# A change to a kernel

A Trainium2 kernel in raw Bass. Each change is traced through the code before it is run; then its result is given, and at the end why.

## The inputs

The reference program's inputs, by name, type and shape:

~~~text
L0_attn_x: float32 [8, 1024, 256]
L0_attn_A: float32 [256, 16, 16]
L0_attn_Bm: float32 [256, 16]
L0_attn_Cm: float32 [256, 16]
L0_attn_Dm: float32 [256]
L0_attn_ln_w: float32 [256]
L0_attn_ln_b: float32 [256]
L0_attn_W_out: float32 [256, 256]
L0_attn_b_out: float32 [256]
L0_ffn_router_weight: float32 [8, 256]
L0_ffn_correction_bias: float32 [8]
L0_ffn_w_gate: float32 [8, 256, 128]
L0_ffn_w_up: float32 [8, 256, 128]
L0_ffn_w_down: float32 [8, 128, 256]
L0_ffn_sw_gate: float32 [256, 128]
L0_ffn_sw_up: float32 [256, 128]
L0_ffn_sw_down: float32 [128, 256]
L1_attn_w_qkv: float32 [768, 256]
L1_attn_w_o: float32 [256, 256]
L1_ffn_wg: float32 [256, 8]
L1_ffn_w1: float32 [8, 256, 1024]
L1_ffn_b1: float32 [8, 1024]
L1_ffn_w2: float32 [8, 1024, 256]
L1_ffn_b2: float32 [8, 256]
~~~

## The kernel

This version passes the check below. Parts that the changes do not touch are left out, as marked.

~~~python
import concourse.bass as bass
from concourse import mybir
from contextlib import ExitStack
class Steps:
    def __init__(self, eng, sem):
        self.eng, self.sem, self.n, self.trip, self.per, self.base, self.first = eng, sem, 0, None, 0, 0, 0
    def mark(self, ins):
        ins.then_inc(self.sem, 1)
        self.n += 1
    def value(self):
        return self.n if self.trip is None else self.trip * self.per + (self.n - self.first * self.per)
    def settle(self):
        self.eng.wait_ge(self.sem, self.value())
    def run(self, ins):
        self.mark(ins)
        self.settle()
    def enter(self, trip, per, first=0):
        self.trip, self.per, self.base, self.first = trip, per, self.n, first
# ... lines 19 to 24 left out
):
# ... lines 26 to 29 left out
    P = 128
    NB, S, D = x_in.shape
    TB = S // P
    NT = NB * TB
    N = NB * S
# ... lines 35 to 37 left out
    DK = D // P
    E, _, I = wg_in.shape
    H = w1_in.shape[2]
    HK = H // P
    EPS = 1e-5
    ROW = D + 3
    Q0 = 2 * NT + E
    CAP = 2 * N // E
    CT = CAP // P
    TRASH = Q0 * P
# ... lines 48 to 57 left out
    disp = nc.dram_tensor("dispatched", [TRASH + 2 * N, ROW], f32).ap()
# ... lines 59 to 63 left out
    with ctx:
        def sb(name, shape, dt=f32, c=ctx):
            return c.enter_context(nc.sbuf_tensor(name, shape, dt))
# ... lines 67 to 69 left out
        def sem(name):
            if name not in sems:
                sems[name] = ctx.enter_context(nc.semaphore(name))
            return sems[name]
# ... lines 74 to 88 left out
        gates = sb("gates", [P, NT, 2])
# ... lines 90 to 125 left out
        xn = sb("xn", [P, NT, ROW], f32, cX)
        cW = ExitStack()
        raws = [sb("wo_raw", [P, DK, D], f32, cW), sb("wv_raw", [P, DK, D], f32, cW)]
# ... lines 129 to 131 left out
        bo = sb("bo", [P, D], f32, cX)
# ... lines 133 to 141 left out
        cE1 = ExitStack()
        yl = sb("yl", [P, 2, 4, 2, D], f32, cE1)
# ... lines 144 to 155 left out
        rt = [sb(f"rt{i}", [P, NT, E], f32, cQ) for i in range(7)]
        mb = sb("mb", [P, NT, E], bf16, cQ)
        r1 = [sb(f"r1_{i}", [P, NT, 2], f32, cQ) for i in range(6)]
        iq = sb("iq", [P, Q0], f32, cQ)
        iq128 = sb("iq128", [P, Q0], f32, cQ)
        trq = sb("trq", [P, Q0], f32, cQ)
        nvq = sb("nvq", [P, Q0], f32, cQ)
        i64 = sb("i64", [P, NT], f32, cQ)
# ... lines 164 to 166 left out
        vst = sb("vst", [P, 2, P], f32, cS)
        hb = sb("hb", [P, 2, CG, NT], f32, cS)
# ... lines 169 to 175 stand in the diff
        er = sb("er", [P, 2, 4, ROW], f32, cM)
        eT = sb("eT", [P, 2, DK, P], f32, cM)
# ... lines 178 to 180 left out
        ey = sb("ey", [P, 2, 4, D], f32, cM)
        xr = sb("xr", [P, 4, D], f32, cM)
# ... lines 183 to 189 left out
        cE = ExitStack()
        xg = sb("xg", [P, 2, 4, D], f32, cE)
        pair = sb("pair", [P, 2, DK, 4 * P], f32, cE)
        xT4, gT4 = pair[:, 0, :, :], pair[:, 1, :, :]
        sl4 = sb("sl4", [P, 4 * P], f32, cE)
# ... lines 195 to 203 stand in the diff
        attr = sb("attr", [P, D], f32, cE)
        est = sb("est", [P, 4, 6], f32, cE)
        emv = sb("emv", [P, 4, 2], f32, cE)
        evar = sb("evar", [P, 4], f32, cE)
        erstd = sb("erstd", [P, 4], f32, cE)
        enb = sb("enb", [P, 4], f32, cE)
        lt1 = sb("lt1", [P, P], f32, cE)
        lg1 = sb("lg1", [P, NT, E], f32, cE)
        oh1 = sb("oh1", [P, 2, TB, E], f32, cE)
        qa = sb("qa", [P, 2, TB, E], f32, cE)
        keys = sb("keys", [P, 2, TB], f32, cE)
        tops = sb("tops", [P, 2, TB], f32, cE)
        pos = sb("pos", [P, 2, TB], f32, cE)
        fits = sb("fits", [P, 2, TB], f32, cE)
        place = sb("place", [P, 2, TB], f32, cE)
# ... lines 219 to 222 left out
        slot1 = sb("slot1", [P, NT, 2], u32, cE)
# ... lines 224 to 255 left out
        bank = [pb(f"bank{i}", [P, 512]) for i in range(8)]
# ... lines 257 to 305 left out
        while todo:
            chunk()
# ... lines 308 to 314 stand in the diff
        def _(sp):
            sp.dma_start(bcg[0:NG, :], Bm_in.rearrange("(g l) n -> g (l n)", l=CG)).then_inc(sem("state_in"), 16)
            sp.dma_start(bcg[NG:2 * NG, :], Cm_in.rearrange("(g l) n -> g (l n)", l=CG)).then_inc(sem("state_in"), 16)
            sp.dma_start(cb[:, :], cb_in.partition_broadcast(P)).then_inc(sem("cb_in"), 16)
            with nc.allow_non_contiguous_dma(reason="small"):
# ... lines 320 to 328 left out
                for j, v in enumerate((lnw_in, lnb_in)):
# ... lines 330 to 361 left out
                sp.wait_ge(sem("wT_ps"), 3)
                for k, wd in ((0, swg_in), (1, swu_in)):
                    sp.dma_start(sgu[:, :, k * I:(k + 1) * I], wd.rearrange("(k p) i -> p k i", p=P)).then_inc(sem("shared_in"), 16)
                sp.dma_start(sdn[:, :], swd_in).then_inc(sem("shared_in"), 16)
                sp.dma_start(bo[:, :], bout_in.partition_broadcast(P)).then_inc(sem("shared_in"), 16)
                with sp.Fori(1, Q0 // 8) as t:
                    for r in range(2):
# ... lines 369 to 371 left out
                        if r == 0:
                            sp.sem_inc(sem("xr_out"), 16)
                            sp.wait_ge(sem("xr_out"), t * 32 - 16)
                            sp.dma_start(xr[:, :, :], x_h[ds(t - 1, 1)].rearrange("o p t d -> p (o t) d")).then_inc(sem("xr_in"), 16)
                    sp.wait_ge(sem("xr_sum"), t)
                    sp.dma_start(xres[ds(t - 1, 1)].rearrange("o p t d -> p (o t) d"), xr[:, :, :]).then_inc(sem("xr_out"), 16)
# ... lines 378 to 380 left out
                sp.dma_start(wg1[:, :, 0:E], wgate_in.rearrange("(k p) e -> p k e", p=P)).then_inc(sem("wg1_in"), 16)
                def store(b):
                    sp.wait_ge(sem("att_add"), b + 1)
                    sp.dma_start(o_v[b], yb[:, b * TB:(b + 1) * TB, :]).then_inc(sem("residual_out"), 16)
                for n in range(2 * NB):
                    if n >= 2:
                        sp.wait_ge(sem("x1_sum"), n - 1)
                    sp.dma_start(xg[:, n % 2, :, :], xres[n]).then_inc(sem(f"xg_in{n % 2}"), 16)
                    sp.dma_start(yl[:, n % 2, :, :, :], y_h[n]).then_inc(sem(f"yl_in{n % 2}"), 16)
# ... lines 390 to 402 stand in the diff
                        sp.wait_ge(sem("f_idx"), n - 1)
                    sp.dma_start(fr[:, r, :, :], disp1[ds(n, 1)].rearrange("o p t c -> p (o t) c")).then_inc(sem(f"fr_in{r}"), 16)
# ... lines 405 to 410 left out
        def _(pool):
            nc.gpsimd.memset(rw[:, :, :], 0.0).then_inc(sem("zeroed"), 1)
            for j, (ap, v) in enumerate(((ident, 0.0), (tri, 1.0), (ones_b, 1.0), (mask8, 1.0), (half_neg, -0.5), (zeros, 0.0))):
# ... lines 414 to 432 left out
            nc.gpsimd.iota(xn[:, :, D:D + 1], [[2 * P, NT], [0, 1]], base=0, channel_multiplier=2, **io).then_inc(sem("consts"), 1)
            nc.gpsimd.memset(xn[:, :, D + 2:D + 3], 0.0).then_inc(sem("consts"), 1)
# ... lines 435 to 439 left out
            nc.gpsimd.iota(iq[:, :], [[1, Q0]], base=0, channel_multiplier=0, **io).then_inc(sem("iotas"), 1)
            nc.gpsimd.iota(iq128[:, :], [[P, Q0]], base=0, channel_multiplier=0, **io).then_inc(sem("iotas"), 1)
            nc.gpsimd.iota(trq[:, :], [[P, Q0]], base=2 * N, channel_multiplier=1, **io).then_inc(sem("iotas"), 1)
            nc.gpsimd.iota(pad_trash[:, :], [[P, E]], base=TRASH, channel_multiplier=1, **io).then_inc(sem("iotas"), 1)
            nc.gpsimd.iota(i64[:, :], [[P, NT]], base=0, channel_multiplier=0, **io).then_inc(sem("iotas"), 1)
# ... lines 445 to 447 left out
            pool.wait_ge(sem("filled0"), 16 * (Q0 // 2 - NT))
            for i in range(NT):
                for k in range(2):
                    nc.gpsimd.indirect_dma_start(disp, bass.IndirectOffsetOnAxis(ap=slot_u[:, i, k:k + 1], axis=0),
                                                 xn[:, i, :], None).then_inc(sem("dispatched0"), 16)
# ... lines 453 to 456 left out
            pool.wait_ge(sem("dispatched0"), 16 * (2 * NT + E))
            pool.sem_inc(sem("rows_stored"), 1)
            def results_out(t, norm):
                for r in range(2):
                    pool.wait_ge(sem("e_idxu"), t * 2 + (r + 1))
                    for a in range(4):
# ... lines 463 to 466 left out
                        pool.wait_ge(sem("ey"), t * 8 + (4 * r + a + 1))
                        pool.sem_inc(sem("pool_passed"), 1)
                        nc.gpsimd.indirect_dma_start(yexp, bass.IndirectOffsetOnAxis(ap=eidx[:, r, a, :], axis=0), ey[:, r, a, :], None).then_inc(sem(f"e_out{r}"), 16)
            results_out(0, False)
            with pool.Fori(1, Q0 // 8) as t:
                results_out(t, True)
            for r in range(2):
                pool.wait_ge(sem(f"e_out{r}"), 64 * (Q0 // 8))
# ... lines 475 to 477 left out
            for k in range(2):
                nc.gpsimd.iota(ff[:, k, :], [[P, NT]], base=TRASH + k * N, channel_multiplier=1, **io).then_inc(sem("consts1"), 1)
                nc.gpsimd.memset(sgn[:, k, :], 1.0 - 2.0 * k).then_inc(sem("consts1"), 1)
            nc.gpsimd.iota(t128[:, :, :], [[0, E], [P, CT]], base=0, channel_multiplier=1, **io).then_inc(sem("consts1"), 1)
            nc.gpsimd.memset(tq1[:, :], float(2 * N)).then_inc(sem("consts1"), 1)
            nc.gpsimd.iota(ef[:, 0:E * CT], [[1, E], [0, CT]], base=0, channel_multiplier=0, **io).then_inc(sem("consts1"), 1)
# ... lines 484 to 516 stand in the diff
            def split(k, e, r):
                hi, lo = ((w1h, w1l), (w2h, w2l))[k]
# ... lines 519 to 523 left out
                nc.gpsimd.tensor_tensor(lo[r][:, :, :].rearrange(fl), wr[:, :], hi[r][:, :, :].rearrange(fl), ALU.subtract).then_inc(sem("w_split"), 1)
# ... lines 525 to 528 left out
            def partial(e, jb):
# ... lines 530 to 535 left out
                elif jb >= 2:
# ... lines 537 to 541 left out
                for j in range(4):
                    nc.gpsimd.indirect_dma_start(fp[:, par, j, :], None, o_rows, bass.IndirectOffsetOnAxis(ap=idxu[:, par, j, :], axis=0),
                                                 bounds_check=N - 1, oob_is_err=False).then_inc(sem(f"fp_in{par}"), 16)
            def put2(e, jb):
                n, par = e * 4 + jb, jb % 2
                pool.wait_ge(sem("fy"), n + 1)
                pool.sem_inc(sem("pool_passed"), 1)
                for j in range(4):
# ... lines 550 to 556 stand in the diff
            pool.wait_ge(sem("residual_out"), 16 * NB)
            partial(0, 0)
# ... lines 559 to 586 left out
        def _(act):
# ... lines 588 to 590 left out
            for c in range(NG // 8):
                act.wait_ge(sem("at_ps"), c + 1)
                nc.scalar.activation(vb[:, 8 * c:8 * c + 8, P:], bank[3 + c % 2][:, :].rearrange("p (g m) -> p g m", g=8), ACT.Copy).then_inc(sem("at_bd"), 1)
            act.wait_ge(sem("bv_ps"), 2)
            nc.scalar.activation(vb[:, :, P - 1:P], bank[7][:, 2 * NG:3 * NG].unsqueeze(2), ACT.Copy).then_inc(sem("at_bd"), 1)
# ... lines 596 to 601 left out
            def store_turn(b, h):
# ... lines 603 to 606 left out
                nc.scalar.activation(xt[:, n % 4, :, :, :], view(0, "p (a c m) -> p a c m", a=2, c=DK), ACT.Copy).then_inc(sem("xt_ready0"), 1)
            def store_logits(b):
# ... lines 609 to 611 left out
                nc.scalar.activation(lt[:, :], bank[2][:, 0:2 * P], ACT.Copy).then_inc(sem("lt"), 1)
# ... lines 613 to 616 left out
            def store_chunk(n):
                lv, g, gr = chunks[n]
                m = 1 << lv
                if n == level(LV - 1)[0][0]:
                    act.wait_ge(sem("v_done"), n)
                    nc.scalar.activation(vv[:, :, m:P], vb[:, :, m:P], ACT.Copy).then_inc(sem("v_half"), 1)
                    nc.scalar.activation(vv[:, :, P:P + 1], bc[:, NG:2 * NG].unsqueeze(2), ACT.Copy).then_inc(sem("v_half"), 1)
# ... lines 624 to 631 left out
                nc.scalar.activation(vb[:, g:g + gr, P:], ps[:, :, m:], ACT.Copy).then_inc(sem("v_done"), 1)
# ... lines 633 to 643 left out
            for c in range(NG // 4):
                act.wait_ge(sem("kp_ps"), c + 1)
                nc.scalar.activation(kev[:, 4 * c:4 * c + 4, :], bank[3 + c % 2][0:CG, :].rearrange("p (g j) -> p g j", g=4), ACT.Copy).then_inc(sem("k_out"), 1)
            for c in range(NG // 4):
                act.wait_ge(sem("kp_ps"), NG // 4 + (c + 1))
                nc.scalar.activation(pt[:, 4 * c:4 * c + 4, :], bank[5 + c % 2][:, :].rearrange("p (g j) -> p g j", g=4), ACT.Copy).then_inc(sem("pt"), 1)
            act.wait_ge(sem("state_made"), 1)
            for c in range(NG // GC):
                act.wait_ge(sem("g_ps"), c + 1)
                odd = bank[3 + c % 4][:, :].rearrange("p (g t o) -> p g t o", g=GC, o=2)[:, :, :, 1]
                nc.scalar.activation(godd[:, GC * c:GC * c + GC, :], odd, ACT.Copy, scale=mask2[:, 1:2]).then_inc(sem("g_odd"), 1)
            act.wait_ge(sem("routed0"), 3)
            def copy_v(g, r):
# ... lines 657 to 659 left out
                nc.scalar.activation(vst[:, r:r + 1, :], vv[:, ds(g, 1), 0:P], ACT.Copy).then_inc(sem("vst"), 1)
            def store_y(g, r):
                act.wait_ge(sem("y_ps"), g + 1)
                act.sem_inc(sem("act_passed"), 1)
                nc.scalar.activation(yb[:, :, ds(g * CG, CG)], view(6 + r, "p (l i) -> p i l", l=CG), ACT.Copy).then_inc(sem("y_done"), 1)
# ... lines 665 to 673 left out
            def expert0(q, r, parts=(0, 1, 2)):
                if 0 in parts:
# ... lines 676 to 678 left out
                    nc.scalar.activation(eT[:, r, :, :], bank[r][:, 0:DK * P].rearrange("p (k m) -> p k m", k=DK), ACT.Copy).then_inc(sem("eT"), 1)
# ... lines 680 to 684 left out
                if 2 in parts and (not isinstance(q, int) or q >= 2):
# ... lines 686 to 688 left out
                    nc.scalar.activation(ehT[:, r, :], bank[4 + r][:, 0:P], ACT.Copy).then_inc(sem("ehT"), 1)
# ... lines 690 to 699 left out
            with act.Fori(2, Q0 // 8) as t:
# ... lines 701 to 704 left out
            expert0(Q0, Q0 % 2, (1, 2))
            expert0(Q0 + 1, (Q0 + 1) % 2, (2,))
            for a in range(4):
                z_norm(2 * NB - 1, a)
            def end_norm(n):
# ... lines 710 to 716 stand in the diff
                    act.wait_ge(sem("gu4_ps"), n)
                for k in range(DK):
                    nc.scalar.activation(xT4[:, k, :], bank[k][:, :], ACT.Copy).then_inc(sem("xT4"), 1)
            def end_gelu(n):
# ... lines 721 to 723 left out
                for k in range(DK):
                    nc.scalar.activation(gT4[:, k, :].rearrange("p (a m) -> p a m", a=4), view(k, "p (a m) -> p a m", a=4)[:, :, ::-1], ACT.Gelu,
                                         bias=cols[:, 2 + k:3 + k], scale=cols[:, k:k + 1]).then_inc(sem("gT4"), 1)
            def end_silu(n):
                act.wait_ge(sem("gu4_ps"), n + 1)
                if n:
                    act.wait_ge(sem("hT4"), n)
                nc.scalar.activation(sl4[:, :], bank[2][:, :], ACT.Silu).then_inc(sem("sl4"), 1)
            def end_nT(n, j):
# ... lines 733 to 735 left out
                for k in range(DK):
                    nc.scalar.activation(nT[:, j, k, :], bank[6][:, k * 2 * P:(k + 1) * 2 * P], ACT.Copy,
                                         accum_out=xsum[:, k, n // 2, 2 * (n % 2) + j:2 * (n % 2) + j + 1]).then_inc(sem("nT"), 1)
            def end_lt(n):
# ... lines 740 to 742 left out
                nc.scalar.activation(lt1[:, :], bank[7][:, 0:P], ACT.Copy).then_inc(sem("lt1"), 1)
            def end_lg(n):
                act.wait_ge(sem("lx1_ps"), n + 1)
# ... lines 746 to 755 stand in the diff
                    act.wait_ge(sem("att_add"), b)
                nc.scalar.activation(attr[:, :], bank[3][:, 0:D], ACT.Copy).then_inc(sem("attr"), 1)
            act.wait_ge(sem("cols_in"), 32)
            act.wait_ge(sem("ey_ps"), Q0)
# ... lines 760 to 762 left out
            for n in range(2 * NB):
                more = n + 1 < 2 * NB
                b = (n - 3) // 2
                if more:
# ... lines 767 to 790 left out
            for hi, raw, k in ((w1h0, w1_raw, 1), (w2h0, w2_raw, 2)):
                act.wait_ge(sem(f"w{k}_first"), 16)
                nc.scalar.activation(hi[:, :, :], raw[:, :, :], ACT.Copy).then_inc(sem("w_high"), 1)
# ... lines 794 to 796 left out
            def high(n):
                act.wait_ge(sem("fT_ps"), n + 1)
                act.wait_ge(sem("h_ps"), n * HK)
                for k in range(DK):
                    nc.scalar.activation(fTh[:, k, :], bank[k][:, :], ACT.Copy).then_inc(sem("fTh"), 1)
# ... lines 802 to 811 left out
            for k in range(DK):
                nc.scalar.activation(fTh[:, k, :], bank[k][:, :], ACT.Copy).then_inc(sem("fTh"), 1)
# ... lines 814 to 827 left out
        def _(pe):
            pe.wait_ge(sem("consts"), 9)
            def turn(b, h):
# ... lines 831 to 860 left out
            def double(n):
# ... lines 862 to 864 left out
                if before(n):
                    pe.wait_ge(sem("u_done"), sum(not u_on_act(i) for i in range(before(n))))
# ... lines 867 to 943 left out
            def out_pair(u, h2):
                t = u * 2 + h2
                for r in range(2):
# ... lines 947 to 950 left out
                    nc.tensor.matmul(bank[6 + r][:, :], vst[:, r, :], hb[:, r, :, :].rearrange("p l i -> p (l i)"),
                                     start=True, stop=False, skip_group_check=True)
                    pe.wait_ge(sem(f"th_in{2 * h2 + r}"), u * 16 + 16)
                    for l in range(CG):
                        last = nc.tensor.matmul(bank[6 + r][:, l * NT:(l + 1) * NT], th[:, 2 * h2 + r, l, :],
                                                xn[:, :, ds(t * 2 * CG + (r * CG + l), 1)].rearrange("p i o -> p (i o)"),
                                                start=False, stop=(l == CG - 1), skip_group_check=True)
                    last.then_inc(sem("y_ps"), 1)
            for h2 in range(2):
                out_pair(0, h2)
            with pe.Fori(1, NG // TR) as u:
# ... lines 962 to 975 stand in the diff
                def read(t, a):
                    pe.reg_load(regs[a + 3], tile_e[0:1, ds(t * 8 + a, 1)])
                def value(a):
                    return bass.RuntimeValue.of_register_unchecked(regs[a + 3], min_val=0, max_val=E - 1)
# ... lines 980 to 1003 left out
            def down0(q, r, e):
                pe.wait_ge(sem("ehT"), q + 1)
                if not isinstance(q, int) or q >= 2:
                    pe.wait_ge(sem("ey"), q - 1)
                nc.tensor.matmul(bank[6 + r][:, 0:D], ehT[:, r, :], wdn[:, ds(e, 1), :].rearrange("p o d -> p (o d)"),
                                 start=True, stop=True).then_inc(sem("ey_ps"), 1)
            def eight(t, first=False, last=False):
                regs, read_expert, expert_of = expert_registers("first_expert" if first else "end_expert" if last else "expert")
                if not first:
                    read_expert(t, -1)
                for a in range(8):
                    q = t * 8 + a
                    if not first or a >= 1:
                        up0(q - 1, (a + 1) % 2, expert_of(a - 1))
                    if a < 2 and not first:
# ... lines 1019 to 1021 left out
                        turn0(q + 1, (a + 1) % 8, (t + (a + 1) // 8) * 16 + 16)
                    if not first or a >= 2:
# ... lines 1024 to 1029 stand in the diff
                    pe.free_register(reg)
            turn0(0, 0, 16)
            eight(0, True)
            with pe.Fori(1, Q0 // 8 - 1) as t:
                eight(t)
            eight(Q0 // 8 - 1, last=True)
            regs, read_expert, expert_of = expert_registers("last_expert")
            for a in (-3, -2, -1):
                read_expert(Q0 // 8, a)
            up0(Q0 - 1, 1, expert_of(-1))
            back0(Q0 - 2, 0)
            down0(Q0 - 3, 1, expert_of(-3))
            back0(Q0 - 1, 1)
            down0(Q0 - 2, 0, expert_of(-2))
            down0(Q0 - 1, 1, expert_of(-1))
            for reg in regs:
                pe.free_register(reg)
            def end_xT(n):
                if n:
                    pe.wait_ge(sem("gT4"), n * 2)
# ... lines 1050 to 1060 left out
            def end_gu(n):
                pe.wait_ge(sem("xT4"), n * 2 + 2)
                if n:
                    pe.wait_ge(sem("hT4"), n)
# ... lines 1065 to 1071 left out
            def out_bank(a):
                return bank[4 + a // 2][:, (a % 2) * D:(a % 2 + 1) * D]
            def end_out(n):
                pe.wait_ge(sem("gT4"), n * 2 + 2)
# ... lines 1076 to 1093 stand in the diff
                    for a in range(2):
                        last = nc.tensor.transpose(bank[6][:, (2 * k + a) * P:(2 * k + a + 1) * P], xn[:, 4 * n + 2 * j + a, k * P:(k + 1) * P], ident[:, :])
                last.then_inc(sem("nT_ps"), 1)
            def end_logits(n):
# ... lines 1098 to 1108 stand in the diff
                                                start=(k == 0), stop=(k == DK - 1), tile_position=(0, t * QT), skip_group_check=True)
                last.then_inc(sem("lgT_ps"), 1)
            def end_lx(n):
                pe.wait_ge(sem("lt1"), n + 1)
                nc.tensor.transpose(bank[7][:, 3 * P:4 * P], lt1[:, :], ident[:, :]).then_inc(sem("lx1_ps"), 1)
            def end_ranks(u):
                nt = units[u][1]
                pe.wait_ge(sem("mb1"), u + 1)
                rk = bank[7][:, 0:2 * (nt + 1) * E].rearrange("p (k t e) -> p k t e", k=2, e=E)
                nc.tensor.matmul(rk[:, :, 0:nt, :], tri[:, :], mb1[:, :, 0:nt, :], start=True, stop=False, skip_group_check=True)
# ... lines 1119 to 1137 stand in the diff
            end_gu(0)
# ... lines 1139 to 1158 stand in the diff
                if more:
                    end_zT(n + 1)
                if n:
                    end_logits(n - 1)
                if more:
                    end_gu(n + 1)
                if n:
# ... lines 1166 to 1178 stand in the diff
                for k in range(DK):
                    for a in range(4):
                        last = nc.tensor.transpose(bank[k][:, a * P:(a + 1) * P], fr[:, r, a, k * P:(k + 1) * P], ident[:, :])
                last.then_inc(sem("fT_ps"), 1)
            def up2(e, n, r):
                pe.wait_ge(sem("w_split"), e * 4 + 2)
                pe.wait_ge(sem("fTl"), n * 2 + 4)
                for j in range(HK):
                    pe.wait_ge(sem("hf"), n * HK + (j + 1))
                    o, w = bank[2 + j % 2], j * P
                    first = True
                    for k in range(DK):
                        for wt, xx in ((w1h, fTh), (w1l, fTh), (w1h, fTl)):
                            last = nc.tensor.matmul(o[:, :], wt[r][:, k, w:w + P], xx[:, k, :], start=first, stop=(k == DK - 1 and xx is fTl))
                            first = False
# ... lines 1194 to 1222 left out
        def _(dve):
# ... lines 1224 to 1286 left out
            chosen, placed = [], []
# ... lines 1288 to 1463 left out
            for c in range(1, TB - 1):
                dve.wait_ge(sem("step_ps"), c)
                v.tensor_tensor(hs[:, :, :, c + 1], bank[5][:, 0:NG * NB].rearrange("p (g b) -> p g b", g=NG), gbt[:, :, :, c], ALU.add).then_inc(sem("states"), 1)
            dve.wait_ge(sem("states"), TB)
            def spread(t):
                for r in range(2):
                    if not isinstance(t, int):
                        dve.wait_ge(sem("y_ps"), t * 2 + (r - 1))
                    sh = [P, CG, NT]
                    v.tensor_tensor(hb[:, r, :, :], hs[:, ds(t * 2 + r, 1), :, :].rearrange("p o b t -> p o (b t)").broadcast_to(sh),
                                    mask8[:, :].unsqueeze(2).broadcast_to(sh), ALU.mult).then_inc(sem("hb"), 1)
# ... lines 1475 to 1482 stand in the diff
                z.run(v.tensor_tensor(idx[:, :], er[:, r, :, D + 1], ef[:, ds(u * 4, 4)], ALU.is_equal))
                z.run(v.tensor_tensor(idx[:, :], idx[:, :], er[:, r, :, D], ALU.add))
# ... lines 1485 to 1488 left out
            def expert0(q, a, t, parts=(0, 1)):
# ... lines 1490 to 1496 left out
                if 1 in parts and (loop or q >= 2):
# ... lines 1498 to 1505 left out
                    v.tensor_copy(ey[:, half, b % 4, :], bank[6 + r][:, 0:D]).then_inc(sem("ey"), 1)
            def z_norm(n, a):
                i = ds(n, 1)
# ... lines 1509 to 1515 stand in the diff
                    z.settle()
                    dve.sem_inc(sem("dve_passed"), 1)
                    for j in range(4):
                        z.mark(v.bn_aggr(zmv[:, j, :], zst[:, j, :]))
# ... lines 1520 to 1533 stand in the diff
            z.leave(Q0 // 8 - 1)
            for a in range(2):
                expert0(Q0 + a, a, Q0 // 8, (1,))
            y = st
            def stats(n):
                for a in range(4):
                    y.mark(v.bn_stats(est[:, a, :], yb[:, n * 4 + a, :]))
                y.settle()
                for a in range(4):
# ... lines 1543 to 1549 stand in the diff
                dve.wait_ge(sem("x1_rstd"), n + 1)
                y.run(v.scalar_tensor_tensor(out=enb[:, :], in0=emv[:, :, 0], scalar=-1.0, in1=erstd[:, :], op0=ALU.mult, op1=ALU.mult))
                dve.sem_inc(sem("x1_shift"), 1)
            def end_hidden(n):
                dve.wait_ge(sem("sl4"), n + 1)
# ... lines 1555 to 1569 stand in the diff
                    y.mark(v.tensor_tensor(yb[:, n * 4 + 2 * h:n * 4 + 2 * h + 2, :].rearrange("p a d -> p (a d)"),
                                           xg[:, n % 2, 2 * h:2 * h + 2, :].rearrange("p a d -> p (a d)"), bank[4 + h][:, :], ALU.add))
                y.settle()
                dve.sem_inc(sem("x1_sum"), 1)
            def end_tokens(b):
                dve.wait_ge(sem("nT"), 8 * b + 8)
                y.run(v.tensor_reduce(xtot[:, :], xsum[:, :, b, :], AX.X, ALU.add))
                dve.sem_inc(sem("xtot"), 1)
            def end_attention(b):
                dve.wait_ge(sem("attr"), b + 1)
                rows_ = yb[:, b * TB:(b + 1) * TB, :]
                v.tensor_tensor(rows_, rows_, attr[:, :].unsqueeze(1).broadcast_to([P, TB, D]), ALU.add).then_inc(sem("att_add"), 1)
            def be(ap, nt):
                return ap.unsqueeze(1).broadcast_to([P, nt, E])
            def bt(ap, nt):
# ... lines 1585 to 1592 left out
            def end_choose(u):
                t0, nt = units[u]
                tiles = slice(t0, t0 + nt)
                dve.wait_ge(sem("lg1"), (t0 + nt) // 4)
                m = lg1[:, tiles, :]
                pick(m, 0, nt)
                y.run(v.scalar_tensor_tensor(out=m, in0=oh1[:, 0, 0:nt, :], scalar=-BIG, in1=m, op0=ALU.mult, op1=ALU.add))
                pick(m, 1, nt)
                y.run(v.tensor_copy(mb1[:, :, 0:nt, :], oh1[:, :, 0:nt, :]))
                dve.sem_inc(sem("mb1"), 1)
                y.mark(v.tensor_tensor(xn[:, tiles, D + 2], tops[:, 1, 0:nt], tops[:, 0, 0:nt], ALU.subtract))
                y.run(v.tensor_scalar(xn[:, tiles, D + 1], keys[:, 1, 0:nt], -1.0, float(E), ALU.mult, ALU.add))
            def end_slots(u):
                t0, nt = units[u]
                tiles = slice(t0, t0 + nt)
                rk = bank[7][:, 0:2 * (nt + 1) * E].rearrange("p (k t e) -> p k t e", k=2, e=E)
                qs, oh, po, fi, pl, fs = (x[:, :, 0:nt] for x in (qa[:, :, :, :], oh1[:, :, :, :], pos[:, :, :], fits[:, :, :], place[:, :, :], firsts[:, :].unsqueeze(1)))
                dve.wait_ge(sem("rk_ps"), u + 1)
                y.run(v.tensor_tensor(qs, rk[:, :, 0:nt, :], carry[:, :, :].unsqueeze(2).broadcast_to([P, 2, nt, E]), ALU.add))
                y.run(v.tensor_tensor(carry[:, :, :], carry[:, :, :], rk[:, :, nt, :], ALU.add))
                dve.sem_inc(sem("rk_read"), 1)
                y.run(v.tensor_tensor(qs, qs, oh, ALU.mult))
                y.run(v.tensor_reduce(po, qs, AX.X, ALU.add))
                y.mark(v.tensor_tensor(qs[:, 0], oh[:, 1], be(carry[:, 0, :], nt), ALU.mult))
                y.run(v.tensor_scalar(fi[:, 0], po[:, 0], float(CAP), None, ALU.is_lt))
                y.mark(v.tensor_reduce(fs[:, 0], qs[:, 0], AX.X, ALU.add))
                y.run(v.tensor_tensor(po, po, sgn[:, :, 0:nt], ALU.mult))
                y.mark(v.scalar_tensor_tensor(out=fi[:, 1], in0=fs[:, 0], scalar=-float(CAP), in1=po[:, 1], op0=ALU.add, op1=ALU.is_lt))
                y.run(v.scalar_tensor_tensor(out=pl, in0=keys[:, :, 0:nt], scalar=-float(CAP), in1=kf[:, :, tiles], op0=ALU.mult, op1=ALU.add))
                y.run(v.tensor_tensor(pl, pl, po, ALU.add))
# ... lines 1623 to 1662 stand in the diff
            y.mark(v.tensor_scalar(c8[:, :], carry[:, 1, :], -1.0, float(CAP), ALU.mult, ALU.add))
            y.run(v.tensor_tensor(vq3, t128[:, :, :], carry[:, 0, :].unsqueeze(2).broadcast_to(ct8), ALU.is_lt))
            y.run(v.tensor_tensor(t128[:, :, :], t128[:, :, :], c8[:, :].unsqueeze(2).broadcast_to(ct8), ALU.is_ge))
            y.run(v.tensor_tensor(vq3, vq3, t128[:, :, :], ALU.max))
            y.run(v.tensor_tensor(t128[:, :, :], vq3, tq3, ALU.mult))
            y.run(v.tensor_tensor(tq3, tq3, t128[:, :, :], ALU.subtract))
            end_attention(NB - 1)
            for k, (hi, lo, raw) in enumerate(((w1h0, w1l0, w1_raw), (w2h0, w2l0, w2_raw))):
                dve.wait_ge(sem("w_high"), k + 1)
                v.tensor_tensor(lo[:, :, :], raw[:, :, :], hi[:, :, :], ALU.subtract).then_inc(sem("w_split"), 2)
# ... lines 1673 to 1676 left out
            def low(n, r, w, half):
                dve.wait_ge(sem("fTh"), n * 2 + 2)
                for k in range(DK):
                    v.tensor_tensor(fTl[:, k, :], bank[k][:, :], fTh[:, k, :], ALU.subtract).then_inc(sem("fTl"), 1)
# ... lines 1681 to 1690 left out
            def hidden(n):
                if not isinstance(n, int) or n >= 1:
                    dve.wait_ge(sem("f_ps"), n)
                for j in range(HK):
                    dve.wait_ge(sem("hf"), n * HK + (j + 3))
                    u.run(v.tensor_copy(hTh[:, j, :], hf[:, j % 2, :]))
                    v.tensor_tensor(hTl[:, j, :], hf[:, j % 2, :], hTh[:, j, :], ALU.subtract).then_inc(sem("h_lo"), 1)
# ... lines 1698 to 1720 left out
            first = (HK + 4 + 8)
# ... lines 1722 to 1755 left out
~~~

## The check

Each version is built for the chip and then run in the instruction-level simulator with its race detector on. The run must end, and the outputs must be finite and agree with the reference within bounds. A version can fail by a data race, a semaphore race, a deadlock, NaN or inf, wrong values, a read of memory that it has not written, or a refusal by the build. The simulator fills memory that was never written with NaN and refuses most reads of bytes that still belong to an earlier tile.

## Change 1, to the kernel above

~~~diff
--- before.py
+++ after.py
@@ -169,7 +169,7 @@
         raws.append(sb("wa_raw", [P, DK, D], f32, cS))
         cS.close()
         woT = sb("woT", [P, DK, D], f32, cE1)
-        wvT = sb("wvT", [P, DK, D], f32, cE1)
+        wM = sb("wM", [P, DK, D], f32, cE1)
         waT = sb("waT", [P, DK, D], f32, cE1)
         cM = ExitStack()
         wdn = sb("wdn", [P, E, D], f32, cM)
@@ -195,9 +195,6 @@
         hT4 = sb("hT4", [P, 4 * P], f32, cE)
         nT = sb("nT", [P, 2, DK, 2 * P], f32, cE)
         wg1 = sb("wg1", [P, DK, 32], f32, cE)
-        bo_r = sb("bo_r", [33, D], f32r, cE)
-        bo_h = sb("bo_h", [33, D], f32r, cE)
-        one_r = sb("one_r", [33, P], f32r, cE)
         xsum = sb("xsum", [P, DK, NB, TB // 2], f32, cE)
         xtot = sb("xtot", [P, DK], f32, cE)
         vrep = sb("vrep", [P, DK, P], f32, cE)
@@ -308,7 +305,14 @@
             plan.append(("route", 2, 0))
         def u_on_act(n):
             return alone <= n < shared
-        units = [(b * TB, TB) for b in range(NB - 1)] + [((NB - 1) * TB, TB // 2), ((NB - 1) * TB + TB // 2, TB // 2)]
+        whole = NB - 3
+        units = [(b * TB, TB) for b in range(whole)] + [(h * TB // 2, TB // 2) for h in range(2 * whole, 2 * NB)]
+        NU = len(units)
+        due = [(u, k, t0 + m) for u, (t0, nt) in enumerate(units) for k in (1, 0) for m in range(nt)]
+        def ending(step):
+            return [u for u, (t0, nt) in enumerate(units) if (t0 + nt) // 4 - 1 == step]
+        def placed(u, turn):
+            return sum(nt for t0, nt in units[turn:u + 1:2])
         block = ctx.enter_context(nc.Block())
         disp_fill = disp[0:TRASH, :].rearrange("(a p) c -> p a c", p=P)
         @block.sync
@@ -390,13 +394,15 @@
                     if n >= 6 and n % 2 == 0:
                         store((n - 6) // 2)
                     if n == 13:
-                        sp.wait_ge(sem("half_dispatched"), 16 * NT)
+                        sp.wait_ge(sem("half_dispatched"), 1)
                         sp.dma_start(w1_raw[:, :, :], w1_v[0]).then_inc(sem("w1_first"), 16)
                         sp.dma_start(w2_raw[:, :, :], w2_v[0]).then_inc(sem("w2_first"), 16)
                         sp.dma_start(b1c[:, :, :], b1_in.rearrange("e (k p) -> p e k", p=P)).then_inc(sem("b1_in"), 16)
                 for b in range(NB - 3, NB):
                     store(b)
-                sp.wait_ge(sem("dispatched1"), 16 * NT)
+                sp.wait_ge(sem("firsts1"), 16 * NT)
+                for turn in range(2):
+                    sp.wait_ge(sem(f"seconds{turn}"), 16 * placed(NU - 1, turn))
                 def rows(n, r, first):
                     if not first:
                         sp.wait_ge(sem("fT_ps"), n - 1)
@@ -484,33 +490,29 @@
             def pows(n):
                 pool.wait_ge(sem("x1_var"), n + 1)
                 nc.gpsimd.tensor_tensor(erstd[:, :], evar[:, :], half_neg[:, 0:4], ALU.pow).then_inc(sem("x1_rstd"), 1)
-            def put1(u, first, last):
-                if u < 0:
-                    return
-                t0, nt = units[u]
-                pool.wait_ge(sem("slot1"), u + 1)
-                pool.wait_ge(sem("n1"), (t0 + nt) // 4)
-                if first == 0 and u:
-                    late = t0 > NT // 2
-                    pool.wait_ge(sem("dispatched1" if late else "half_dispatched"), 16 * 2 * (t0 - late * (NT // 2)))
-                for m in range(first, last):
-                    i = t0 + m // 2
-                    nc.gpsimd.indirect_dma_start(disp, bass.IndirectOffsetOnAxis(ap=slot1[:, i, m % 2:m % 2 + 1], axis=0),
-                                                 xn[:, i, :], None).then_inc(sem("dispatched1" if t0 >= NT // 2 else "half_dispatched"), 16)
+            def put1(first, last):
+                for s_ in range(first, last):
+                    u, k, i = due[s_]
+                    t0, nt = units[u]
+                    if k == 1 and i == t0:
+                        pool.wait_ge(sem("slot1"), u + 1)
+                        pool.wait_ge(sem("n1"), (t0 + nt) // 2)
+                    if k == 0 and i == t0 and u:
+                        pool.wait_ge(sem(f"seconds{(u - 1) % 2}"), 16 * placed(u - 1, (u - 1) % 2))
+                    if k == 0 and i == t0 == NT // 2:
+                        pool.wait_ge(sem("firsts1"), 16 * i)
+                        pool.sem_inc(sem("half_dispatched"), 1)
+                    nc.gpsimd.indirect_dma_start(disp, bass.IndirectOffsetOnAxis(ap=slot1[:, i, k:k + 1], axis=0),
+                                                 xn[:, i, :], None).then_inc(sem(f"seconds{u % 2}" if k else "firsts1"), 16)
+            out = ready = 0
             for n in range(2 * NB):
-                if n % 2:
-                    put1((n - 5) // 2, 12, 16)
-                    if n == 2 * NB - 1:
-                        put1((n - 3) // 2, 0, 2)
-                    pows(n)
-                    put1((n - 3) // 2, 2 if n == 2 * NB - 1 else 0, 4)
-                else:
-                    put1((n - 4) // 2, 4, 8)
-                    pows(n)
-                    put1((n - 4) // 2, 8, 12)
-            put1(NB - 2, 4, 16)
-            put1(NB - 1, 0, TB)
-            put1(NB, 0, TB)
+                ready += sum(2 * units[u][1] for u in ending(n - 2))
+                early = min(ready, out + 2)
+                put1(out, early)
+                pows(n)
+                out = min(ready, early + 8)
+                put1(early, out)
+            put1(out, 2 * NT)
             def load_w(k, e, r):
                 src = (w1_v, w2_v)[k][ds(e, 1)].rearrange("o p k h -> p (o k) h")
                 pool.dma_start(wr[:, :].rearrange("p (k h) -> p k h", k=(DK, HK)[k]), src).then_inc(sem("wr_in"), 16)
@@ -550,7 +552,9 @@
                     nc.gpsimd.indirect_dma_start(o_rows, bass.IndirectOffsetOnAxis(ap=idxu[:, par, j, :], axis=0), fp[:, par, j, :], None,
                                                  bounds_check=N - 1, oob_is_err=False).then_inc(sem(f"f_out{par}"), 16)
             pool.wait_ge(sem("att_add"), NB)
-            pool.wait_ge(sem("dispatched1"), 16 * NT)
+            pool.wait_ge(sem("firsts1"), 16 * NT)
+            for turn in range(2):
+                pool.wait_ge(sem(f"seconds{turn}"), 16 * placed(NU - 1, turn))
             nc.gpsimd.memset(fp[:, :, :, :].rearrange("p a b d -> p (a b d)"), 0.0).then_inc(sem("fp_zero"), 1)
             load_b(0, 0)
             pool.wait_ge(sem("fp_zero"), 1)
@@ -710,7 +714,8 @@
                 act.wait_ge(sem("x1_shift"), n + 1)
                 for a in range(4):
                     last = nc.scalar.activation(xn[:, n * 4 + a, 0:D], yb[:, n * 4 + a, :], ACT.Identity, bias=enb[:, a:a + 1], scale=erstd[:, a:a + 1])
-                last.then_inc(sem("n1"), 1)
+                    if a % 2:
+                        last.then_inc(sem("n1"), 1)
             def end_xT(n):
                 act.wait_ge(sem("xT_ps"), n + 1)
                 if n:
@@ -746,10 +751,10 @@
                 nc.scalar.activation(lg1[:, 4 * n:4 * n + 4, :], bank[7][:, 3 * P:4 * P].rearrange("p (t e) -> p t e", t=4)[:, :, 0:E],
                                      ACT.Copy).then_inc(sem("lg1"), 1)
             def end_vrep(b):
-                act.wait_ge(sem("val_ps"), b + 1)
+                act.wait_ge(sem("xtot"), b + 1)
                 if b:
                     act.wait_ge(sem("att_ps"), b)
-                nc.scalar.activation(vrep[:, :, :], bank[2][:, 0:DK].unsqueeze(2).broadcast_to([P, DK, P]), ACT.Copy).then_inc(sem("vrep"), 1)
+                nc.scalar.activation(vrep[:, :, :], xtot[:, :].unsqueeze(2).broadcast_to([P, DK, P]), ACT.Copy).then_inc(sem("vrep"), 1)
             def end_attr(b):
                 act.wait_ge(sem("att_ps"), b + 1)
                 if b:
@@ -962,14 +967,20 @@
                 for h2 in range(2):
                     out_pair(u, h2)
             pe.wait_ge(sem("wraw_in"), 48)
-            for j in range(3):
+            for j in (2, 0):
                 for kd in range(DK):
                     for ko in range(DK):
                         last = nc.tensor.transpose(bank[j][:, kd * D + ko * P:kd * D + (ko + 1) * P],
                                                    raws[j][:, ko, kd * P:(kd + 1) * P], ident[:, :])
                 last.then_inc(sem("wT_ps"), 1)
-            pe.wait_ge(sem("wT"), 3)
             pe.wait_ge(sem("y_done"), NG)
+            pe.wait_ge(sem("wT"), 1)
+            for kd in range(DK):
+                for m in range(DK):
+                    last = nc.tensor.matmul(bank[7][:, kd * D:(kd + 1) * D], raws[1][:, m, kd * P:(kd + 1) * P], waT[:, m, :],
+                                            start=(m == 0), stop=(m == DK - 1), skip_group_check=True)
+            last.then_inc(sem("wT_ps"), 1)
+            pe.wait_ge(sem("wT"), 2)
             pe.wait_ge(sem("wgu_in"), 32)
             def expert_registers(name):
                 regs = [pe.alloc_register(f"{name}{i}") for i in range(3 + 8)]
@@ -1024,6 +1035,7 @@
                         back0(q - 2, a % 2)
                     if first and a == 3:
                         pe.wait_ge(sem("wdn_in"), 16)
+                        pe.wait_ge(sem("wT"), 3)
                     if not first or a >= 3:
                         down0(q - 3, (a + 1) % 2, expert_of(a - 3))
                 for reg in regs:
@@ -1076,18 +1088,15 @@
                 if n:
                     pe.wait_ge(sem("x1_sum"), n)
                 for a in range(4):
-                    if a % 2 == 0:
-                        nc.tensor.matmul(bank[4 + a // 2][:, :].rearrange("p (c d) -> p c d", c=2), one_r[:, :],
-                                         bo_r[:, :].unsqueeze(1).broadcast_to([33, 2, D]), start=True, stop=False, skip_group_check=True)
                     for k in range(DK):
-                        nc.tensor.matmul(out_bank(a), gT4[:, k, a * P:(a + 1) * P], woT[:, k, :], start=False, stop=False, skip_group_check=True)
+                        nc.tensor.matmul(out_bank(a), gT4[:, k, a * P:(a + 1) * P], woT[:, k, :], start=(k == 0), stop=False, skip_group_check=True)
             def end_shared(n):
                 pe.wait_ge(sem("hT4"), n + 1)
                 for a in range(4):
                     last = nc.tensor.matmul(out_bank(a), hT4[:, a * P:(a + 1) * P], sdn[:, :], start=False, stop=True, skip_group_check=True)
                 last.then_inc(sem("o_ps"), 1)
             def end_rows(n, j):
-                pe.wait_ge(sem("n1"), n + 1)
+                pe.wait_ge(sem("n1"), 2 * n + j + 1)
                 if n or j:
                     pe.wait_ge(sem("nT"), 4 * n + 2 * j)
                 for k in range(DK):
@@ -1098,11 +1107,10 @@
                 pe.wait_ge(sem("nT"), 4 * n + 4)
                 if n:
                     pe.wait_ge(sem("lg1"), n)
-                b = (n - 2) // 2
-                if n % 2 == 0 and b >= 0:
-                    pe.wait_ge(sem("rk_read"), b + 1)
-                if n == 2 * NB - 1:
-                    pe.wait_ge(sem("rk_read"), NB)
+                else:
+                    pe.wait_ge(sem("wg1_in"), 16)
+                for u in ending(n - 1):
+                    pe.wait_ge(sem("rk_read"), u + 1)
                 for k in range(DK):
                     for t in range(4):
                         last = nc.tensor.matmul(bank[7][t * QT:(t + 1) * QT, 0:P], wg1[:, k, :], nT[:, t // 2, k, (t % 2) * P:(t % 2 + 1) * P],
@@ -1119,19 +1127,12 @@
                 for d in range(1, nt + 1):
                     last = nc.tensor.matmul(rk[:, :, d:nt + 1, :], ones_b[:, :], mb1[:, :, 0:nt + 1 - d, :], start=False, stop=(d == nt), skip_group_check=True)
                 last.then_inc(sem("rk_ps"), 1)
-            def end_val(b):
-                pe.wait_ge(sem("xtot"), b + 1)
-                for m in range(DK):
-                    for k in range(DK):
-                        last = nc.tensor.matmul(bank[2][:, m:m + 1], wvT[:, k, m * P:(m + 1) * P], xtot[:, k:k + 1], start=(k == 0), stop=(k == DK - 1))
-                last.then_inc(sem("val_ps"), 1)
             def end_att(b):
                 pe.wait_ge(sem("vrep"), b + 1)
                 for k in range(DK):
-                    last = nc.tensor.matmul(bank[3][:, 0:D], vrep[:, k, :], waT[:, k, :], start=(k == 0), stop=(k == DK - 1))
+                    last = nc.tensor.matmul(bank[3][:, 0:D], vrep[:, k, :], wM[:, k, :], start=(k == 0), stop=(k == DK - 1))
                 last.then_inc(sem("att_ps"), 1)
             pe.wait_ge(sem("shared_in"), 64)
-            pe.wait_ge(sem("wg1_in"), 16)
             pe.wait_ge(sem("ey"), Q0)
             end_xT(0)
             end_zT(0)
@@ -1139,20 +1140,16 @@
             for n in range(2 * NB):
                 more = n + 1 < 2 * NB
                 b = (n - 3) // 2
-                if n == 0:
-                    pe.wait_ge(sem("bo_r"), 1)
                 end_out(n)
-                if n % 2 and b >= 0:
-                    pe.wait_ge(sem("hT4"), n + 1)
-                    end_val(b)
                 if more:
                     end_xT(n + 1)
-                if n % 2 and b >= 0:
-                    end_ranks(b)
+                for u in ending(n - 2):
+                    end_ranks(u)
                 if n:
                     end_rows(n - 1, 0)
                 end_shared(n)
                 if n % 2 and b >= 0:
+                    pe.wait_ge(sem("hT4"), n + 1)
                     end_att(b)
                 if n:
                     end_rows(n - 1, 1)
@@ -1166,13 +1163,12 @@
                     end_lx(n - 1)
             n = 2 * NB - 1
             end_rows(n, 0)
-            end_ranks(NB - 1)
+            end_ranks(NU - 2)
             end_rows(n, 1)
             end_logits(n)
             end_lx(n)
-            end_val(NB - 1)
+            end_ranks(NU - 1)
             end_att(NB - 1)
-            end_ranks(NB)
             def turn2(n, r, w):
                 pe.wait_ge(sem(f"fr_in{r}"), w)
                 pe.wait_ge(sem("fTl"), n * 2 + 2)
@@ -1475,8 +1471,8 @@
             spread(0)
             with dve.Fori(1, NG // 2) as t:
                 spread(t)
-            for j, w in enumerate((woT, wvT, waT)):
-                dve.wait_ge(sem("wT_ps"), j + 1)
+            for n, (w, j) in enumerate(((waT, 2), (woT, 0), (wM, 7))):
+                dve.wait_ge(sem("wT_ps"), n + 1)
                 v.tensor_copy(w[:, :, :].rearrange("p k d -> p (k d)"), bank[j][:, :]).then_inc(sem("wT"), 1)
             z = st
             def numbers(u, r, t):
@@ -1509,7 +1505,6 @@
                 if a == 0:
                     dve.wait_ge(sem("xr_in"), n * 16 + 16)
                     z.run(v.tensor_tensor(xr[:, :, :], xr[:, :, :], xn[:, ds(n * 4, 4), 0:D], ALU.add))
-                    dve.sem_inc(sem("xr_sum"), 1)
                 elif a < 5:
                     z.mark(v.bn_stats(zst[:, a - 1, :], yb[:, ds(n * 4 + (a - 1), 1), :].rearrange("p o d -> p (o d)")))
                 elif a == 5:
@@ -1520,14 +1515,18 @@
                     z.settle()
                     z.run(v.tensor_scalar(zvar[:, i, :], zmv[:, :, 1].unsqueeze(1), EPS, None, ALU.add))
                     dve.sem_inc(sem("z_var"), 1)
+                elif a == 6:
+                    z.run(v.tensor_tensor(xr[:, :, :], xr[:, :, :], bo[:, :].unsqueeze(1).broadcast_to([P, 4, D]), ALU.add))
+                    dve.sem_inc(sem("xr_sum"), 1)
                 elif a == 7:
                     dve.wait_ge(sem("z_rstd"), n + 1)
                     z.run(v.scalar_tensor_tensor(out=zshift[:, i, :], in0=zmv[:, :, 0].unsqueeze(1), scalar=-1.0, in1=zrstd[:, i, :], op0=ALU.mult, op1=ALU.mult))
                     dve.sem_inc(sem("z_shift"), 1)
             for q in range(8):
                 expert0(q, q, 0)
+            dve.wait_ge(sem("shared_in"), 64)
             with dve.Fori(1, Q0 // 8) as t:
-                z.enter(t, 19, 1)
+                z.enter(t, 20, 1)
                 for a in range(8):
                     expert0(t * 8 + a, a, t)
                     z_norm(t - 1, a)
@@ -1543,7 +1542,7 @@
                     y.mark(v.bn_aggr(emv[:, a, :], est[:, a, :]))
                 y.settle()
                 if n:
-                    dve.wait_ge(sem("n1"), n)
+                    dve.wait_ge(sem("n1"), 2 * n)
                 y.run(v.tensor_scalar(evar[:, :], emv[:, :, 1], EPS, None, ALU.add))
                 dve.sem_inc(sem("x1_var"), 1)
             def shift(n):
@@ -1555,15 +1554,15 @@
                 if n:
                     dve.wait_ge(sem("o_ps"), n)
                 v.tensor_tensor(hT4[:, :], sl4[:, :], bank[3][:, :], ALU.mult).then_inc(sem("hT4"), 1)
-            def end_experts(n):
+            def end_experts(n, k):
                 r = n % 2
-                dve.wait_ge(sem(f"xg_in{r}"), n // 2 * 16 + 16)
-                dve.wait_ge(sem(f"yl_in{r}"), n // 2 * 16 + 16)
-                for k in range(2):
-                    for a in range(4):
-                        y.mark(v.scalar_tensor_tensor(out=xg[:, r, a, :], in0=yl[:, r, a, k, :], scalar=gates[:, n * 4 + a, k:k + 1],
-                                                      in1=xg[:, r, a, :], op0=ALU.mult, op1=ALU.add))
-                    y.settle()
+                if k == 0:
+                    dve.wait_ge(sem(f"xg_in{r}"), n // 2 * 16 + 16)
+                    dve.wait_ge(sem(f"yl_in{r}"), n // 2 * 16 + 16)
+                for a in range(4):
+                    y.mark(v.scalar_tensor_tensor(out=xg[:, r, a, :], in0=yl[:, r, a, k, :], scalar=gates[:, n * 4 + a, k:k + 1],
+                                                  in1=xg[:, r, a, :], op0=ALU.mult, op1=ALU.add))
+                y.settle()
             def end_sum(n):
                 dve.wait_ge(sem("o_ps"), n + 1)
                 for h in range(2):
@@ -1623,40 +1622,37 @@
                 y.run(v.tensor_tensor(pl, pl, fi, ALU.mult))
                 y.run(v.tensor_tensor(slot1[:, tiles, :].rearrange("p t k -> p k t"), pl, ff[:, :, tiles], ALU.add))
                 dve.sem_inc(sem("slot1"), 1)
+            dve.wait_ge(sem("ey"), Q0)
             dve.wait_ge(sem("consts1"), 9)
-            dve.wait_ge(sem("ey"), Q0)
             y.mark(v.tensor_scalar(kf[:, 0, :], ff[:, 0, :], -1.0, float(E * CAP), ALU.mult, ALU.add))
             y.mark(v.tensor_scalar(kf[:, 1, :], ff[:, 1, :], -1.0, float(E * CAP + CAP - 1), ALU.mult, ALU.add))
-            dve.wait_ge(sem("shared_in"), 64)
-            y.run(v.memset(hT4[0:33, 0:D], 0.0))
-            y.run(v.tensor_copy(bo_r[:, :], hT4[0:33, 0:D]))
-            y.mark(v.tensor_copy(bo_r[0:1, :], bo[0:1, :]))
-            y.run(v.tensor_copy(bo_h[:, :], bo[0:33, :]))
-            y.run(v.tensor_tensor(bo_r[32:33, :], bo[32:33, :], bo_h[32:33, :], ALU.subtract))
-            y.run(v.memset(hT4[0:33, 0:P], 1.0))
-            y.run(v.tensor_copy(one_r[:, :], hT4[0:33, 0:P]))
-            dve.sem_inc(sem("bo_r"), 1)
+            end_hidden(0)
+            for k in range(2):
+                end_experts(0, k)
             for n in range(2 * NB):
+                more = n + 1 < 2 * NB
                 b = (n - 3) // 2
-                end_hidden(n)
-                end_experts(n)
-                if n % 2 and b >= 0:
-                    end_slots(b)
+                for u in ending(n - 2):
+                    end_slots(u)
                 end_sum(n)
                 stats(n)
                 if n % 2 == 0 and n:
                     end_tokens(n // 2 - 1)
+                if more:
+                    end_experts(n + 1, 0)
                 shift(n)
-                if n == 2 * NB - 1:
-                    end_choose(NB - 1)
-                    end_slots(NB - 1)
-                if n % 2 and b >= 0:
+                if more and n % 2 and b >= 0:
                     end_attention(b)
-                if n % 2 == 0 and n:
-                    end_choose(n // 2 - 1)
+                if more:
+                    end_experts(n + 1, 1)
+                    end_hidden(n + 1)
+                for u in ending(n - 1):
+                    end_choose(u)
+            end_slots(NU - 2)
+            end_attention(NB - 2)
             end_tokens(NB - 1)
-            end_choose(NB)
-            end_slots(NB)
+            end_choose(NU - 1)
+            end_slots(NU - 1)
             tq3 = tq1[:, :].rearrange("p (e t) -> p e t", e=E)
             vq3 = vq1[:, :].rearrange("p (e t) -> p e t", e=E)
             ct8 = [P, E, CT]
~~~

### Trace

1. Hunks in order.
   - `wvT` becomes `wM`, same shape.
   - `bo_r`, `bo_h` and `one_r` are dropped.
   - `units` is redefined; `due`, `ending` and `placed` are new. The last units become half size.
   - SP waits use `half_dispatched` 1, `firsts1` and `seconds0/1`.
   - Pool `put1` is rewritten over `due`, and its final waits change.
   - ACT posts `n1` twice per group. `end_vrep` reads `xtot` from SBUF instead of bank 2.
   - PE transposes j = 2, 0, then multiplies `raws[1]` by `waT` into bank 7. A `wT` 3 wait precedes the first `down0`.
   - `end_out` loses the bias matmul and takes `start=(k == 0)`, banks 4 and 5.
   - `end_rows`, `end_logits`, `end_val`, `end_att` and the PE main loop are reordered.
   - DVE copies weights in a new order and adds `bo` to `xr` at a == 6, with 20 steps per trip. Its end loop is reordered.

2. Sizes. SP stores b at even n >= 6, then `range(NB - 3, NB)`. Covering every b once gives NB = 8, so 2*NB = 16. With `xres[n]` holding 4 tiles, TB = 8 and NT = 64. The DVE loop must cover n = 0..15 through `z_norm(t - 1, a)`, so Q0//8 = 17, Q0 = 136 and E = 8. The bank views `kd * D` with two chunks give D = 256 and DK = 2.

3. Is `wM` the right product? The old form was val[m] = sum over k of wvT[k,m]·xtot[k], then val·waT. `raws[1][:, m, kd*P:(kd+1)*P]` as lhsT has rows m and columns k. The result is sum over m of wv[m,k]·waT[m,d], chunk kd in columns kd*D. This equals the old composite. The second start, for kd = 1, clears the bits of kd = 0, but that group is already finished, and clearing bits keeps the data. Correct values.

4. Ordering of that product. `waT` is copied after `wT_ps` 1, posted by the j = 2 transposes, and PE waits `wT` 1. Bank 7's last reader, ACT, is covered by `y_done` NG. DVE copies bank 7 after `wT_ps` 3. `down0(0)` uses bank 6 and `down0(1)` uses bank 7, both after `wT` 3. Banks 0 and 2 are covered by `wT` 2. SP overwrites the raw weights with `sgu`, `sdn` and `bo` only after `wT_ps` 3, which includes the read of `raws[1]`. Closed.

5. Does `z.enter(t, 20, 1)` count properly? The a == 6 branch adds one `z.run`, so 19 + 1 = 20. `bo` arrives under `shared_in` 64, which is four DMAs of 16, and DVE waits for that before the loop. `xr_sum` moves behind the `bo` add, after its settle, so SP's store of `xr` follows. Bias is added once per row. Closed.

6. Units. whole = 5. Units 0-4 hold 8 tiles and end at steps 1, 3, 5, 7, 9. Units 5-10 hold 4 tiles and end at steps 10..15, so NU = 11. PE runs `end_ranks` for `ending(n - 2)`: n = 3 gives u0, n = 11 gives u4, n = 12 gives u5, n = 15 gives u8. Then `NU - 2` = 9 and `NU - 1` = 10. DVE `end_choose` for `ending(n - 1)` gives u9 at n = 15, then slots 9, choose 10, slots 10. The orders match.

7. Bank 7 at the end phase. `end_logits(n - 1)` in iteration n waits `rk_read` for `ending(n - 2)`, exactly the ranks just issued. `end_ranks` waits `mb1`, whose choose waited `lg1`, so ACT has finished its bank 7 reads. At the end, `end_logits(15)` waits for u9. Could a cycle form at n = 12? `end_slots(5)` needs `rk_ps` 6, posted by PE before logits(11), and `mb1` 6 came at DVE's n = 11. No cycle.

8. Could `xtot` be overwritten under ACT? `end_tokens(b)` runs at n = 2b+2. `end_attention(b)` at n = 2b+3 waits `attr`, which follows `vrep`, and tokens(b+1) comes at 2b+4. At the tail, attention(6) precedes tokens(7). Closed. `end_att` at n writes bank 3 after waiting `hT4` n + 1, the reader of that bank.

9. Pool semaphores. The first-choice wait for u asks for `placed(u-1, ...)`. Unit u+1, the next of that parity, has issued nothing yet, so the count is the exact total. At i = 32 (u = 4), `firsts1` waits 16*32 = 512 with exactly 32 issued. All xn tiles below 32 were also read by seconds 0-3, already waited. Seconds of unit u are tested against `carry` including unit u, so they do not collide with firsts of u. Firsts of u+1 may overwrite them and wait first. `n1` of (t0+nt)//2 matches two posts per four tiles. SP's wait at n = 13 is met: `ready` is 80 at n = 11 and entry 72 opens the gate. Closed.

10. `end_out`, n = 0. `out_bank(0)` is bank 4 columns 0:256 and `out_bank(1)` is bank 4 columns 256:512, on all 128 partitions. Issue order:
    - a = 0, k = 0, start: bank 4's bits cleared, columns 0:256 set.
    - a = 0, k = 1: adds.
    - a = 1, k = 0, start: what does it clear?
    - a = 1, k = 1: adds on columns 256:512.

    The Trainium skill's PSUM page says a first matmul clears the written bits of the whole 2 KiB bank over the quadrants written, not only its own columns. So after a = 1 starts, columns 0:256 keep their data with clear bits.

11. Are those columns still open? Both k matmuls pass `stop=False`, and `end_shared(n)` then issues `nc.tensor.matmul(out_bank(a), hT4..., sdn..., start=False, stop=True)`. For a = 0 the bits are clear, so the product replaces the gT·woT sum. For a = 1 they are set and it adds. Bank 5 behaves the same: a = 2 loses its sum and a = 3 keeps it. Between them PE runs `end_xT`, `end_ranks` and `end_rows`, writing other banks, and nothing restores the bits. The removed bias matmul had one start over the full 512 columns, with every later matmul `start=False`; that prevented this. `skip_group_check=True` keeps a group check from refusing it.

12. Consequence. `end_sum` adds bank 4 and bank 5 to `xg`. Tiles a = 0 and a = 2 of every group, half of all rows, lack the mixer output. Everything stays finite, and statistics, routing and outputs follow the wrong residual. This occurs on every schedule, since PE order fixes it.

13. Weighing. The product into bank 7, the half units, the two-parity counters and the `xr` bias add all close. The certain fault is the second start in a bank whose first group is still open. No race, hang or refusal was found ahead of it. The forecast is finite but wrong values; the remaining doubt is whether the simulator's clear covers the whole bank.

Verdict before the run: it gives wrong values (chance of passing: 13 in 100).

### Result

The version deadlocked.

~~~text
DeadlockException: Deadlock detected!
simulate(): machine quiescent with 7 timeline(s) still parked — deadlock:
  Core 0: DVE waits for PE, PE waits for SP, SP waits for DVE.
  The program has branches, so an instruction said to be still to come may never run.
  Core 0: DVE is stuck at I-12291 (TensorCopy, kernel.py:1502): ey_ps (Sem209) is 12 and must be >= 13. PE I-6649 (Matmult, kernel.py:1019) adds 1 on each pass of its loop, and PE is stuck in that loop at I-6918; 18 more instructions would add to it.
  Core 0: PE is stuck at I-6918 (EventSemaphore, just before kernel.py:999): er_in0 (Sem123) is 32 and must be >= 48. SP I-167 (DMACopy, kernel.py:375) adds 16 on each pass of its loop, and SP is stuck in that loop at I-191.
  Core 0: SP is stuck at I-191 (DMACopy, kernel.py:381): xr_sum (Sem132) is 0 and must be >= 1. DVE I-12296 (EventSemaphore, just before kernel.py:1492) would add 1, but comes 3 instructions after I-12291, where DVE is stuck.
  Core 0: PL is stuck at I-856 (EventSemaphore, just before kernel.py:475): ey (Sem162) is 12 and must be >= 13. DVE I-12104 (TensorCopy, kernel.py:1502) adds 1 on each pass of its loop, and DVE is stuck in that loop at I-12291; 9 more instructions would add to it.
  Core 0: ACT is stuck at I-2790 (EventSemaphore, just before kernel.py:693): ehT_ps (Sem206) is 13 and must be >= 14. PE I-6638 (Matmult, kernel.py:1014) adds 1 on each pass of its loop, and PE is stuck in that loop at I-6918; 17 more instructions would add to it.
~~~

## Trying a fix

Step 5 closed the `xr_sum` move too early. In trip t = 1, DVE (`ey_ps` 12, needs 13) is in `expert0(14, 6, 1)`, before `z_norm(0, 6)`, which now holds the `xr_sum` post. The thirteenth `ey_ps` is `down0(12)`, at a = 7 of PE's `eight(1)`, behind `turn0(16)`, which needs `er_in0` 48. PE sees 32; SP's next trip supplies the rest, but SP's first trip waits for `xr_sum` 1. The change moved that post across this ring. The post must precede `expert0(14)`; branch a == 0 has both operands, posted there before, and keeps 20 steps per trip. Steps 10 to 12 also hold: `end_out` starts a second group in a bank whose first is open, so only even a may start.

~~~diff
--- before.py
+++ after.py
@@ -1090,5 +1090,5 @@
                 for a in range(4):
                     for k in range(DK):
-                        nc.tensor.matmul(out_bank(a), gT4[:, k, a * P:(a + 1) * P], woT[:, k, :], start=(k == 0), stop=False, skip_group_check=True)
+                        nc.tensor.matmul(out_bank(a), gT4[:, k, a * P:(a + 1) * P], woT[:, k, :], start=(k == 0 and a % 2 == 0), stop=False, skip_group_check=True)
             def end_shared(n):
                 pe.wait_ge(sem("hT4"), n + 1)
@@ -1506,4 +1506,6 @@
                     dve.wait_ge(sem("xr_in"), n * 16 + 16)
                     z.run(v.tensor_tensor(xr[:, :, :], xr[:, :, :], xn[:, ds(n * 4, 4), 0:D], ALU.add))
+                    z.run(v.tensor_tensor(xr[:, :, :], xr[:, :, :], bo[:, :].unsqueeze(1).broadcast_to([P, 4, D]), ALU.add))
+                    dve.sem_inc(sem("xr_sum"), 1)
                 elif a < 5:
                     z.mark(v.bn_stats(zst[:, a - 1, :], yb[:, ds(n * 4 + (a - 1), 1), :].rearrange("p o d -> p (o d)")))
@@ -1516,7 +1518,4 @@
                     z.run(v.tensor_scalar(zvar[:, i, :], zmv[:, :, 1].unsqueeze(1), EPS, None, ALU.add))
                     dve.sem_inc(sem("z_var"), 1)
-                elif a == 6:
-                    z.run(v.tensor_tensor(xr[:, :, :], xr[:, :, :], bo[:, :].unsqueeze(1).broadcast_to([P, 4, D]), ALU.add))
-                    dve.sem_inc(sem("xr_sum"), 1)
                 elif a == 7:
                     dve.wait_ge(sem("z_rstd"), n + 1)
~~~

With the bias added at a == 0, `xr_sum` is posted before `expert0(14)`, so SP can store and go on to the loads that PE awaits. The first add settles before the second, and the trip count stays 20. In `end_out`, odd a finds its bits clear and overwrites, while the even group stays open for `end_shared`. The end phase has not yet run; the main risk is a wait there against ACT's order in left-out lines. Chance of passing: 77 in 100.

The patched version failed with a data race.

~~~text
RaceCondition: Single-core race (core 0)
WRITE(carry) without proper synchronization with prior op READ(xr) that updates xr_out to 512, but this WRITE only waited on xr_out >= 496. The prior op is SDMA packets on HWDGE queue of SP (qSPDynamicHW) engines 0,1,2,3,4,5,6,7,8,9,10,11,12,13,14,15 (#128 on engine 0).
Prior Instruction I-191 :  SP DMACopy wait:S[xr_sum]>=R[SP_SP___fori_148_i_snap_151] out=[dt.float32@x_and_norm_set:R[SP_tmp_178][[1024, 128], [1, 1024]], R64[SP_bcreg1_lo:SP_bcreg1_hi]] in=[dt.float32@xr_set:[[1024, 128], [1, 1024]], R64[SP_bcreg1_lo:SP_bcreg1_hi]] queue=qSPDynamicHW mode=Copy oob_is_err=True cce_op=AluOpType.bypass single_packet=False ant_dge_precooked=True  update:S[xr_out]+=16
Current Instruction I-887 :  PL Memset out=[dt.float32@carry_set:[[16, 128], [1, 16]]] mode=Const constant=0  update:S[consts1]++1
~~~

### A second try, on top of the first

The deadlock is gone, and a race that it hid now shows. Pool's memset of `carry` writes bytes that SP's copy I-191 from `xr` to `xres` still reads: that copy brings `xr_out` to 512, while Pool is ordered only behind 496. The loop has Q0 // 8 - 1 = 16 trips, each adding 16 by `sem_inc` and 16 by the store, so 512 is the last store's completion. The printed tail of Pool waits only for `e_out0` and `e_out1`, which do not imply that store. Likely trigger: dropping `bo_r`, `bo_h` and `one_r` moved the later tiles of `cE`, `carry` among them, onto `xr`. Pool must wait for all 512 before its tail writes; a wait there covers every `consts1` tile, and DVE waits for `consts1`.

~~~diff
--- before.py
+++ after.py
@@ -477,4 +477,5 @@
             with pool.Fori(1, Q0 // 8) as t:
                 results_out(t, True)
+            pool.wait_ge(sem("xr_out"), 32 * (Q0 // 8 - 1))
             for r in range(2):
                 pool.wait_ge(sem(f"e_out{r}"), 64 * (Q0 // 8))
~~~

The wait for 512 counts every increment of `xr_out`, so the last read of `xr` is over before `carry` and the other constants are written. SP's last store depends on loads and on DVE's `xr_sum`, none of which needs Pool's tail, so no new ring is seen. The remaining risk is another tile that the dropped ones moved, onto bytes a left-out line still reads, or a wait of the end phase. The wait itself is safe. Chance of passing: 70 in 100.

The patched version passed the check.

The pass confirms the three mends together: the early `xr_sum`, the single start per bank and the wait on `xr_out`. None was tested alone, and the patched version was not run on a chip. The patch cures the faults; Pool's constants give up any overlap with the last `xr` store. "Pool must wait" is too strong: separate bytes would also do. The layout trigger rested on left-out lines.

## Why change 1 failed

The deciding rule comes from the code: a wait that holds back a load must not need work that the load feeds. Before the change, the increment at `a == 0` kept it, because DVE posted before it needed the late block. Circular waits would hang a chip as well; the Trainium skill's page on debugging hangs names unsatisfiable waits as a cause.

The second fault is a race over reused memory. A store may read its source until its completion count is full, so another engine may write those bytes only when it is ordered behind the end of that read, as by a wait for the full count. The trips of SP's loop leave one store that no later trip waits for, and the order that Pool already had stopped short of it. Such a write could spoil the stored residual on a chip. What kept `carry` clear of that store before the change is likely the old layout, which left-out lines hide.

The trace in hindsight. Step 5 went wrong. It counted 19 + 1 = 20, checked that "SP's store of `xr` follows", and closed. It treated the later increment only as a safety question, never asked what else SP's wait holds back, and did not set `expert0` at a = 6 beside the PE schedule.

Step 1 noted that `bo_r`, `bo_h` and `one_r` were dropped, but no step asked which bytes the later tiles of `cE` would then reuse, or which wait ends the last reads of those bytes. Step 13's "No race, hang or refusal was found ahead of it" therefore missed both a hang and a race, and its claim that "the `xr` bias add" closes is false.

The fault of steps 10 to 12 follows from the Trainium skill's PSUM page, but no run showed it, as the hang came first and the patch that removed the hang mended it too. The patched version does not have it: `start=(k == 0 and a % 2 == 0)` clears each bank once per group, and the second tile's first matmul overwrites where the bits are clear.

Step 1 lists `end_val` among the reordered parts, although the diff removes it. Step 2 also argues falsely: even n from 6 to 2*NB - 2 stores b = 0 to NB - 4, and `range(NB - 3, NB)` stores the rest, so every b is covered once for any even loop end 2*NB with NB at least 3. The printed stores do not give NB = 8, which the step in effect assumes.

To carry over. When a change moves a semaphore increment later, list what the waiting queue or engine issues after that wait, in later trips of a loop too, and check that nothing the incrementing engine must finish before the increment depends on it. When a change drops, adds or resizes tiles, check what the tiles placed after them now overlap, and that each new write is ordered behind the last access to those bytes.
